# A change to a kernel

A Trainium2 kernel in raw Bass. Each change is traced through the code before it is run; then its result is given, and at the end why.

## The inputs

From the reference program:

~~~python
kernel_name = 'mk_seq_postln_d1_jaxref_r4_a7640d'
_drawn_inputs = setup_inputs
def setup_inputs(seed: int=0):
    np.random.seed(seed)
    _w = jnp.asarray
    def _L0_attn_setup():
        import jax, jax.numpy as jnp
        import numpy as np
        B, S, D, H = (2, 512, 512, 16)
        HD = D // H
        key = jax.random.key(seed)
        kx, kq, kk, kv, ko = jax.random.split(key, 5)
        scale = 1.0 / np.sqrt(D)
        return {'x': jax.random.normal(kx, (B, S, D), dtype=jnp.float32), 'wq': jax.random.normal(kq, (D, D), dtype=jnp.float32) * scale, 'wk': jax.random.normal(kk, (D, D), dtype=jnp.float32) * scale, 'wv': jax.random.normal(kv, (D, D), dtype=jnp.float32) * scale, 'wo': jax.random.normal(ko, (D, D), dtype=jnp.float32) * scale}
    _L0_attn_in = _L0_attn_setup()
    def _L0_ffn_setup():
        import jax, jax.numpy as jnp
        import numpy as np
        RANK = 64
        SCALING = 1.0 / RANK
        TEMPERATURE = 1.0
        key = jax.random.key(seed)
        k_x, k_a, k_b, k_w = jax.random.split(key, 4)
        B_, S, D = (4, 512, 512)
        E, R, O = (8, RANK, 512)
        x = jax.random.normal(k_x, (B_, S, D), dtype=jnp.float32)
        A = jax.random.normal(k_a, (E, R, D), dtype=jnp.float32) * (1.0 / np.sqrt(D))
        Bw = jax.random.normal(k_b, (E, O, R), dtype=jnp.float32) * 0.02
        Wr = jax.random.normal(k_w, (E, D), dtype=jnp.float32) * (1.0 / np.sqrt(D))
        br = jnp.zeros((E,), dtype=jnp.float32)
        return {'x': x, 'A': A, 'B': Bw, 'Wr': Wr, 'br': br}
    _L0_ffn_in = _L0_ffn_setup()
    _d = {'L0_attn_x': _L0_attn_in['x'], 'L0_attn_wq': _L0_attn_in['wq'], 'L0_attn_wk': _L0_attn_in['wk'], 'L0_attn_wv': _L0_attn_in['wv'], 'L0_attn_wo': _L0_attn_in['wo'], 'L0_ffn_A': _L0_ffn_in['A'], 'L0_ffn_B': _L0_ffn_in['B'], 'L0_ffn_Wr': _L0_ffn_in['Wr'], 'L0_ffn_br': _L0_ffn_in['br']}
    _x0 = _d['L0_attn_x']
    _d['L0_attn_x'] = jax.random.normal(jax.random.fold_in(jax.random.key(seed), 1), (4, 1024, 512), dtype=_x0.dtype)
    del _x0
    return _d
def setup_inputs(seed=0):
    import zlib
    import numpy as np
    out = dict(_drawn_inputs(seed))
    spreads = {'L0_ffn_br': (0.0, 0.8)}
    factors = {'L0_ffn_A': 8.0, 'L0_ffn_B': 8.0, 'L0_ffn_Wr': 8.0}
    for name, (base, spread) in spreads.items():
        noise = np.random.default_rng([zlib.crc32(name.encode()), seed]).standard_normal(out[name].shape)
        drawn = base * np.exp(spread * noise) if base else spread * noise
        out[name] = jnp.asarray(drawn.astype(out[name].dtype))
    for name, factor in factors.items():
        out[name] = (out[name] * factor).astype(out[name].dtype)
    return out
~~~

## The kernel

This version passes the check below. Parts that the changes do not touch are left out, as marked.

~~~python
from contextlib import ExitStack
import concourse.bass as bass
from concourse import mybir
def build_attention_lora_moe_block(nc, xT, x, wqT, wkT, wvT, woT, aT, bT, wrT, br, out):
    f32, f32r = mybir.dt.float32, mybir.dt.float32r
    ALU, ACT, AX = mybir.AluOpType, mybir.ActivationFunctionType, mybir.AxisListType
    D, TOK = xT.shape
    B, S, _ = x.shape
    E = br.shape[1]
    R = aT.shape[1] // E
    HD = 32
    H = D // HD
    KT = D // 128
    KB = S // 128
    PAIRS = H // 2
    QUADS = H // 4
    UNITS = 2 * KB
    HALVES = 2 * UNITS
    SLOTS = B * PAIRS
    LAST = SLOTS - 1
    MAXES = 4 * KB
    ADDS = UNITS - 2
    KS = 3 * HD + 2
# ... lines 24 to 35 stand in the diff
        return [(kind, KB * b + first + m) for m in range(n)]
    def expert_pieces(b, fill):
        fill = list(fill)
        some = [len(fill) * (n + 1) // (KB + 2) - len(fill) * n // (KB + 2) for n in range(KB + 2)]
        def take(n):
            return [fill.pop(0) for _ in range(some[n])]
        at = KB * b
        pieces = [("t1", at)] + take(0) + [("lg", at), ("h", at), ("t1", at + 1)] + take(1) + [("t2", at)]
        for t in range(KB):
            if t + 1 < KB:
                pieces += [("lg", at + t + 1), ("h", at + t + 1)]
            pieces += ([("z", at + t)] if t + 1 < KB else [])
            if t + 2 < KB:
                pieces.append(("t1", at + t + 2))
            if t + 1 < KB:
                pieces.append(("t2", at + t + 1))
# ... lines 52 to 58 stand in the diff
            until = total * sum(rooms[:room + 1]) / sum(rooms)
            while n < len(pieces) and (room + 1 == len(rooms) or spent + size[n] / 2 <= until):
                out[-1].append(pieces[n])
# ... lines 62 to 117 stand in the diff
    CLOSING += [("t1", FIRST), ("lg", FIRST), ("h", FIRST), ("t1", FIRST + 1), ("lg", FIRST + 1)]
# ... lines 119 to 127 left out
    NORM, NORMS = {}, []
    for batch in range(B):
        for kind in ("o", "z"):
# ... lines 131 to 136 left out
    def ends(half, kind):
        return [n for k, n in ENDS.get(half, ()) if k == kind]
    ctx = ExitStack()
# ... lines 140 to 158 stand in the diff
        yT, hm, hmT = sb("yT", [128, D]), sb("hm", [128, E * R]), sb("hmT", [128, E * R])
        mxc, mm = sb("mxc", [128, 2, MAXES]), sb("mm", [128, 2, KB])
        mrow = sb("mrow", [2 * KB, 2, 128], f32r)
        ident, ones, rank = sb("ident", [128, 128]), sb("ones", [128, 32]), sb("rank", [128, E])
# ... lines 163 to 167 left out
        eq, eqm, gate = sb("eq", [128, E]), sb("eqm", [128, 1]), sb("gate", [128, E])
        sc, mx, w = [ps(f"sc{i}") for i in range(2)], [ps(f"mx{i}") for i in range(NMX)], [ps(f"w{i}") for i in range(2)]
# ... lines 170 to 177 stand in the diff
        m_loaded = sem("m_loaded")
# ... lines 179 to 185 stand in the diff
        stats_done, mv_done, dev_step, nmr_done = sem("stats_done"), sem("mv_done"), sem("dev_step"), sem("nmr_done")
        y_done, t1_ready, yT_done = sem("y_done"), sem("t1_ready"), sem("yT_done")
        lg_ready, lg_copied, h_ready = sem("lg_ready"), sem("lg_copied"), sem("h_ready")
        nlmax_done, lexp_done, gate_step, hm_done = sem("nlmax_done"), sem("lexp_done"), sem("gate_step"), sem("hm_done")
# ... lines 190 to 196 stand in the diff
        ring = [w[len(ORDER) % 2], mx[0], mx[1], mx[2], sc[0], sc[1], w[1 - len(ORDER) % 2]]
        for n, piece in enumerate(CLOSING):
            late = CLOSING[n - 7] if n > 6 else ORDER[-2] if n == 0 else ORDER[-1] if n == 6 else None
            BANK["last", piece], BEFORE["last", piece] = ring[n % 7], late
        def stack(q, i):
            return (stack0[:, q % 3, :, :], stack1[:, q % 2, :, :])[i]
# ... lines 203 to 213 stand in the diff
            p, k = divmod(v, UNITS)
# ... lines 215 to 218 left out
        def _(sp):
            xT_v = xT.rearrange("(k p) t -> p k t", p=128)
            def load_x(b, c):
# ... lines 222 to 246 stand in the diff
                sp.wait_ge(lo_done, n + 1)
                sp.dma_start(qk_d[b, hi:hi + 2, 128 * g:128 * g + 128, 512 * c:512 * c + 512].rearrange("l d t -> d l t"),
                             split[:, n % 2, :, :].bitcast(f32)).then_inc(qk_stored[n % 2], 16)
            def load_stack(q, i):
                b, h = q // PAIRS, 2 * (q % PAIRS) + i
                for stored in qk_stored:
                    sp.wait_ge(stored, 16 * (2 * (q // 2) + 2))
                free = q - (3, 2)[i]
                if free >= 0:
                    sp.wait_ge(sc_ready, HALVES * (free + 1))
                for n, (k_part, q_part) in enumerate(((K_HI, Q_HI), (K_LO, Q_HI), (K_HI, Q_LO))):
                    sp.dma_start(stack(q, i)[HD * n:HD * n + HD, :, :].bitcast(f32),
                                 qk_d[b, k_part:q_part + 1:q_part - k_part, HD * h:HD * h + HD, :].rearrange("s d t -> d s t")) \
                        .then_inc((loaded0[q % 3], loaded1[q % 2])[i], 16)
            def load_max(q):
                sp.wait_ge(mx_done, TURN["max_t", q] + 1)
                for i in range(2):
                    for a in range(2):
# ... lines 265 to 271 stand in the diff
                    sp.dma_start(spread_s[HD * j:HD * j + HD, :], den_s[HD * j:HD * j + 1, :].rearrange("a (r t) -> a r t", t=16)) \
                        .then_inc(den_spread, 16)
            def store_rec(s):
                sp.wait_ge(rec_done, s + 1)
                sp.dma_start(den_d[s].rearrange("j (r t) -> (j r) t", t=16), spread_s[:, :]).then_inc(rec_stored, 16)
            def load_rden(s):
                sp.wait_ge(rec_stored, 16 * (s + 1))
                for j in range(4):
                    sp.dma_start(den_s[HD * j:HD * j + HD, :], den_d[s, j:j + 1, :].to_broadcast([HD, 512])).then_inc(rden_loaded, 16)
            def store(b, t, n=2):
                sp.wait_ge(out_done, KB * b + t + n)
# ... lines 283 to 307 stand in the diff
                if h == 0:
                    if s + 2 < SLOTS:
# ... lines 310 to 327 stand in the diff
            sp.wait_ge(out_stored, 64 * B + 16)
        @block.gpsimd
        def _(pool):
# ... lines 331 to 335 left out
            pool.memset(mone[:, :], -1.0).then_inc(const_ready, 1)
# ... lines 337 to 359 stand in the diff
                pool.wait_ge(mv_done, group + 1)
                if group:
                    pool.wait_ge(nmr_done, group)
                pool.tensor_tensor(ve[:, 0:n], mv[:, g, 1], eps_s[:, 0:n], ALU.add).then_inc(dev_step, 1)
# ... lines 364 to 400 left out
        @block.tensor
# ... lines 402 to 434 stand in the diff
                                 start=(kt == 0 or only), stop=(kt == KT - 1))
                if kt == KT - 1:
                    done.then_inc(o_ready, 1)
# ... lines 438 to 449 left out
            def lg(n, _, bank):
                pe.wait_ge(yT_done, n + 1)
                for kt in range(KT):
                    done = pe.matmul(bank[:, 0:E], yT[:, 128 * kt:128 * kt + 128], wr_s[:, kt, :], start=(kt == 0), stop=(kt == KT - 1))
                done.then_inc(lg_ready, 1)
# ... lines 455 to 460 stand in the diff
            def t2(n, _, bank):
# ... lines 462 to 464 left out
                done.then_inc(t2_ready, 1)
            def z(n, kt, bank):
                if kt == 0:
                    pe.wait_ge(hmT_done, n + 1)
# ... lines 469 to 480 stand in the diff
                pe.wait_ge(comb_done, q + 1)
                turn = TURN["max_t", q]
                pe.wait_ge(mx_done, turn - NMX + 1)
                pe.transpose(mx[turn % NMX][0:2 * KB, 0:128], mm[:, :, :].rearrange("p i a -> p (i a)"), ident[:, :]).then_inc(mt_ready, 1)
            KIND = {"qk": qk, "v": v, "o": o, "part": part, "t1": t1, "lg": lg, "h": h, "t2": t2, "z": z, "den": den}
            def max_item(g):
                q, m = divmod(g, MAXES)
                i, qb, c = m // (2 * KB), m // 2 % KB, m % 2
                if m % (2 * KB) == 0:
                    pe.wait_ge((loaded0[q % 3], loaded1[q % 2])[i], 48 * (q // (3, 2)[i] + 1))
                if TURN[g] >= NMX:
                    pe.wait_ge(mx_done, TURN[g] - NMX + 1)
                pe.matmul(mx[TURN[g] % NMX][:, :], stack(q, i)[0:3 * HD, 1, 128 * qb:128 * qb + 128],
                          stack(q, i)[0:3 * HD, 0, 512 * c:512 * c + 512], start=True, stop=True).then_inc(mx_ready, 1)
# ... lines 495 to 503 left out
            def out_block(s, kb):
# ... lines 505 to 509 left out
                for c in range(2):
                    for i in range(2):
                        at, head = HD * (2 * c + i), 2 * (s % PAIRS) + i
                        done = pe.matmul(pv[at:at + HD, :], V[:, kb, HD * head:HD * head + HD],
                                         P[:, (UNITS * s + 2 * kb + i) % NP, 512 * c:512 * c + 512],
# ... lines 515 to 521 stand in the diff
                    max_t(n)
# ... lines 523 to 528 left out
            for half in range(HALVES * SLOTS):
# ... lines 530 to 539 stand in the diff
                    out_block(s, (k - 3) // 2)
# ... lines 541 to 546 left out
            for piece in CLOSING:
# ... lines 548 to 551 left out
                else:
                    for c in range(CHUNKS[kind]):
# ... lines 554 to 562 stand in the diff
                    act.wait_ge(add_done, adds_until(unit - NP))
                act.wait_ge(sc_ready, 2 * unit + c + 1)
                act.activation(P[:, unit % NP, 512 * c:512 * c + 512], sc[c][:, :], ACT.Exp).then_inc(exp_done, 1)
# ... lines 566 to 570 left out
            def copy_v(n):
# ... lines 572 to 574 left out
                act.activation(V[:, n % KB, :], BANK["v", n][:, :], ACT.Copy).then_inc(v_done, 1)
            def copy_out(s):
                act.wait_ge(pv_done, KB * (s + 1))
# ... lines 578 to 588 stand in the diff
                    act.wait_ge(m_loaded, 64 * q)
                act.activation(mrow[:, 0, :], mx[TURN["max_t", q] % NMX][0:2 * KB, 0:128], ACT.Copy).then_inc(mhi_done, 1)
# ... lines 591 to 603 left out
            def layer_norm(kind, n):
                b, t = divmod(n, KB)
# ... lines 606 to 614 stand in the diff
                    copy_max(n)
            for half in range(HALVES * SLOTS):
# ... lines 617 to 623 stand in the diff
                for kind, n in ENDS.get(half, ()):
# ... lines 625 to 628 left out
                    elif kind == "t1":
# ... lines 630 to 637 stand in the diff
                    for late in (6, 7):
                        for n in ends(half - late, kind):
# ... lines 640 to 646 stand in the diff
                    if t < 4:
# ... lines 648 to 660 left out
        def _(dve):
            def max_item(g):
                q, m = divmod(g, MAXES)
                dve.wait_ge(mx_ready, g + 1)
                dve.tensor_reduce(mxc[:, q % 2, m:m + 1], mx[TURN[g] % NMX][:, :], AX.X, ALU.max).then_inc(mx_done, 1)
                if m == MAXES - 1:
                    dve.wait_ge(mx_done, TURN[g] + 1)
                    if q:
                        dve.wait_ge(mt_ready, q)
                    dve.tensor_reduce(mm[:, :, :], mxc[:, q % 2, :].rearrange("p (i a c) -> p i a c", i=2, c=2), AX.X,
                                      ALU.max, negate=True).then_inc(comb_done, 1)
            def max_lo(q):
# ... lines 673 to 678 stand in the diff
                                  ALU.subtract).then_inc(lo_done, 1)
            def reciprocal(s):
                dve.wait_ge(den_spread, 64 * (s + 1))
# ... lines 682 to 693 stand in the diff
                                  pv_s[64 * c:64 * c + 64, LAST % 2, :], den_s[64 * c:64 * c + 64, :], ALU.mult).then_inc(norm_done, 1)
# ... lines 695 to 722 left out
            def largest_logit(n, bank):
# ... lines 724 to 730 stand in the diff
                dve.tensor_reduce(lmax[:, :], lsb[:, :], AX.X, ALU.max).then_inc(gate_step, 1)
            def gates(n):
                at = 5 * n
# ... lines 734 to 752 left out
            dve.memset(stack0[3 * HD:KS, :, 0, :].bitcast(f32), 1.0).then_inc(const_ready, 1)
            dve.memset(stack1[3 * HD:KS, :, 0, :].bitcast(f32), 1.0).then_inc(const_ready, 1)
            dve.memset(ones[:, :], 1.0).then_inc(const_ready, 1)
# ... lines 756 to 776 stand in the diff
                        lo_part(n)
# ... lines 778 to 785 left out
                    elif kind == "h":
# ... lines 787 to 793 stand in the diff
            for kind, n in CLOSING:
# ... lines 795 to 801 stand in the diff
                    add_attention(n, bank)
# ... lines 803 to 834 left out
~~~

## The check

Each version is built for the chip and then run in the instruction-level simulator with its race detector on. The run must end, and the outputs must be finite and agree with the reference within bounds. A version can fail by a data race, a semaphore race, a deadlock, NaN or inf, wrong values, a read of memory that it has not written, or a refusal by the build. The simulator fills memory that was never written with NaN and refuses most reads of bytes that still belong to an earlier tile.

## Change 1, to the kernel above

~~~diff
--- before.py
+++ after.py
@@ -24,12 +24,15 @@
     NP, NMX = 6, 3
     LEAD = 4
     MAX_AHEAD = MAXES + 2 * LEAD
+    MAX_AT = 26
     EPS, SCALING = 1e-5, 1.0 / R
     K_HI, K_LO, Q_HI, Q_LO = range(4)
-    QK_OF = ((0, 0), (1, 0), (0, 1), (1, 1))
+    QK_OF = ((0, 0), (0, 1), (1, 0), (1, 1))
+    SLICES = 2 * QUADS
     CHUNKS = {"qk": KT, "v": KT, "o": KT, "part": KT - 1, "h": KT, "z": KT, "t1": 1, "t2": 1, "lg": 1, "den": 1}
-    WEIGHT = {"t1": 2, "t2": 2, "lg": 4, "den": 0}
-    SEGMENTS = ((0, 10), (10, 26), (26, 32))
+    COST = {"qk": 13, "v": 13, "t1": 8, "t2": 8}
+    def cost(kind):
+        return COST.get(kind, 16)
     def qks(b, first, n):
         return [("qk", 16 * b + first + m) for m in range(n)]
     def tiles(kind, b, first, n):
@@ -52,7 +55,7 @@
             pieces += take(t + 2)
         return pieces + fill + [("z", at + KB - 1)]
     def spread(pieces, rooms):
-        size = [WEIGHT.get(kind, 4 * CHUNKS[kind]) for kind, _ in pieces]
+        size = [cost(kind) * CHUNKS[kind] for kind, _ in pieces]
         total, spent, out, n = sum(size), 0, [], 0
         for room in range(len(rooms)):
             out.append([])
@@ -62,56 +65,63 @@
                 spent += size[n]
                 n += 1
         return out
-    PLAN = {}
+    PLAN, FROM, SPLIT_AT = {}, {}, {}
     for batch in range(B):
         at, final = PAIRS * batch, batch + 1 == B
         if batch == 0:
-            PLAN[at] = (qks(0, 8, 1), qks(0, 9, 2), qks(0, 11, 1))
-            PLAN[at + 1] = (qks(0, 12, 1), qks(0, 13, 2), qks(0, 15, 1))
+            PLAN[at], PLAN[at + 1], PLAN[at + 2] = qks(0, 7, 3), qks(0, 10, 3), qks(0, 13, 3)
+            PLAN[at + 3], FROM[at + 3] = qks(1, 0, 1), 25
+            for n in range(3):
+                PLAN[at + 4 + n] = qks(1, 1 + 5 * n, 5)
+            PLAN[at + 7] = tiles("v", 1, 0, 4)
         else:
-            PLAN[at] = (tiles("v", batch, 4, 2), tiles("v", batch, 6, 2) + tiles("o", batch - 1, 0, 1), tiles("o", batch - 1, 1, 1))
-            PLAN[at + 1] = (tiles("o", batch - 1, 2, 2), tiles("o", batch - 1, 4, 3), tiles("o", batch - 1, 7, 1))
-        fill = qks(batch + 1, 0, 14) if not final else []
-        pieces = expert_pieces(batch - 1, fill) if batch else fill
-        rooms = ([2, 3, 1] if batch else [0, 4, 2]) + [2, 3, 1] * 4
-        parts_of = spread(pieces, rooms)
-        for n in range(5):
-            PLAN[at + 2 + n] = tuple(parts_of[3 * n:3 * n + 3])
-        PLAN[at + 7] = (tiles("part", 0, 0, 2), tiles("part", 0, 2, 3), tiles("part", 0, 5, 1)) if final else \
-            (qks(batch + 1, 14, 2), tiles("v", batch + 1, 0, 3), tiles("v", batch + 1, 3, 1))
-    OPENING = qks(0, 0, 4) + tiles("v", 0, 0, 8) + qks(0, 4, 1) + [("max_t", 0)] + qks(0, 5, 3)
-    EARLY, left = {}, MAX_AHEAD
-    for kind, n in tiles("v", 0, 3, 5) + qks(0, 4, 4):
+            PLAN[at] = tiles("v", batch, 4, 4) + tiles("o", batch - 1, 0, 2)
+            PLAN[at + 1] = tiles("o", batch - 1, 2, 6)
+            fill = qks(batch + 1, 0, 13) if not final else []
+            for n, pieces in enumerate(spread(expert_pieces(batch - 1, fill), [1] * 5)):
+                PLAN[at + 2 + n] = pieces
+            PLAN[at + 7] = tiles("part", 0, 0, 6) if final else qks(batch + 1, 13, 3) + tiles("v", batch + 1, 0, 4)
+        if not final:
+            SPLIT_AT[batch + 1] = at + (1 if batch else 3)
+    OPENING = qks(0, 0, 4) + tiles("v", 0, 0, 8) + qks(0, 4, 1) + [("max_t", 0)] + qks(0, 5, 2)
+    EARLY, left = {}, MAXES
+    for kind, n in tiles("v", 0, 3, 5) + qks(0, 4, 1):
         for c in range(CHUNKS[kind]):
-            EARLY[kind, n, c] = min(left, 1 + (c < 3))
+            EARLY[kind, n, c] = min(left, 1 + (c != 1))
             left -= EARLY[kind, n, c]
     AT, ENDS = {}, {}
     ORDER = [piece for piece in OPENING if piece[0] != "max_t"]
     for s in range(SLOTS):
-        for segment, (begin, end) in enumerate(SEGMENTS):
-            pieces = list(PLAN[s][segment])
-            pinned = [("den", s - 1)] if segment == 1 and s else []
-            chunks = [(kind, n, c) for kind, n in pieces for c in range(CHUNKS[kind])]
-            size = [WEIGHT.get(kind, 4) for kind, _, _ in chunks]
-            spent = 0
-            for piece in pinned:
-                AT.setdefault(HALVES * s + begin, []).append((*piece, 0))
-                ENDS.setdefault(HALVES * s + begin, []).append(piece)
-            for (kind, n, c), weight in zip(chunks, size):
-                half = HALVES * s + begin + int((end - begin) * (spent + weight / 2) / sum(size))
-                AT.setdefault(half, []).append((kind, n, c))
-                if c + 1 == CHUNKS[kind]:
-                    ENDS.setdefault(half, []).append((kind, n))
-                spent += weight
-            ORDER += pinned + pieces
+        chunks = [(kind, n, c) for kind, n in PLAN[s] for c in range(CHUNKS[kind])]
+        begin, spent, total = FROM.get(s, 0), 0, sum(cost(kind) for kind, _, _ in chunks)
+        for kind, n, c in chunks:
+            half = HALVES * s + begin + int((HALVES - begin) * (spent + cost(kind) / 2) / total)
+            AT.setdefault(half, []).append((kind, n, c))
+            if c + 1 == CHUNKS[kind]:
+                ENDS.setdefault(half, []).append((kind, n))
+            spent += cost(kind)
+        ORDER += PLAN[s]
+    ITEMS, made = {}, MAXES
+    for half in range(HALVES * SLOTS):
+        until = half + 1 + MAX_AHEAD if half >= HALVES else MAXES + (half + 1) * MAX_AHEAD // HALVES
+        ITEMS[half] = range(made, min(until, MAXES * SLOTS))
+        made = max(made, min(until, MAXES * SLOTS))
+    def second(s):
+        return s % 2 == 1 and (s < PAIRS - 1 or s > PAIRS * (B - 1))
+    def den_at(s):
+        return 10 if second(s) != second(s - 1) or s % PAIRS == 2 else 6
     TURN, turn = {}, 0
-    for step in range(-MAX_AHEAD, HALVES * SLOTS):
-        if step == 0:
-            TURN["max_t", 0], turn = turn, turn + 1
-        if step + MAX_AHEAD < MAXES * SLOTS:
-            TURN[step + MAX_AHEAD], turn = turn, turn + 1
-        if step >= 0 and step % HALVES == SEGMENTS[2][0] and step // HALVES < LAST:
-            TURN["max_t", step // HALVES + 1], turn = turn, turn + 1
+    for g in range(MAXES):
+        TURN[g], turn = turn, turn + 1
+    TURN["max_t", 0], turn = turn, turn + 1
+    for half in range(HALVES * SLOTS):
+        s, h = divmod(half, HALVES)
+        for g in ITEMS[half]:
+            TURN[g], turn = turn, turn + 1
+        if h == MAX_AT and s < LAST:
+            TURN["max_t", s + 1], turn = turn, turn + 1
+        if s and h == den_at(s):
+            TURN["den", s - 1], turn = turn, turn + 1
     TURNS = turn
     FIRST = KB * (B - 1)
     CLOSING = [("part", KB - 2), ("den", LAST), ("part", KB - 1)] + [("o", FIRST + t) for t in range(KB)]
@@ -140,19 +150,26 @@
     with ctx:
         def sb(name, shape, dt=f32):
             return ctx.enter_context(nc.sbuf_tensor(name, shape, dt))
+        def twins(name, shape):
+            with nc.sbuf_tensor(name + "_f", shape, f32) as plain:
+                pass
+            return plain, sb(name, shape, f32r)
         def ps(name):
             return ctx.enter_context(nc.psum_tensor(name, [128, 512], f32))
         def sem(name):
             return ctx.enter_context(nc.semaphore(name))
         qk_d = nc.dram_tensor("qk_parts", (B, 4, D, S), f32).ap()
+        wqk_d = nc.dram_tensor("wqk_parts", (SLICES, 128, 2, KT * 128), f32).ap()
+        wv_d = nc.dram_tensor("wv_parts", (128, 2, KT, D), f32).ap()
         den_d = nc.dram_tensor("den_parts", (SLOTS, 4, 512), f32).ap()
-        wqk_s = sb("wqk_s", [128, 2, 2, KT, 128])
-        wv_s, wo_s, b_s = (sb(n, [128, KT, D]) for n in ("wv_s", "wo_s", "b_s"))
-        a_s, wr_s, br_s = sb("a_s", [128, KT, E * R]), sb("wr_s", [128, KT, E]), sb("br_s", [128, E])
-        xT_s = sb("xT_s", [128, KT, S])
+        wqk_s = sb("wqk_s", [128, 2, 2, KT, 128], f32r)
+        (wide_f, wide), wo_s = twins("wide", [128, 2, KT, D]), sb("wo_s", [128, KT, D])
+        a_s, b_s = wide_f[:, 0, :, :], wide_f[:, 1, :, :]
+        wr_s, br_s = sb("wr_s", [128, KT, E]), sb("br_s", [128, E])
+        xT_f, xT_s = twins("xT_s", [128, 2, KT, S])
         split = sb("split", [128, 2, 2, 512], f32r)
         stack0, stack1 = sb("stack0", [128, 3, 2, S], f32r), sb("stack1", [128, 2, 2, S], f32r)
-        V, P, Psum = sb("V", [128, KB, D]), sb("P", [128, NP, S]), sb("Psum", [128, 2, 2, S])
+        V, P, Psum = sb("V", [128, KB, D]), sb("P", [128, NP, S]), sb("Psum", [128, 2, S])
         attT = sb("attT", [128, KT, S])
         pv_s, den_s, spread_s = sb("pv_s", [128, 2, 512]), sb("den_s", [128, 512]), sb("spread_s", [128, 16])
         r = sb("r", [128, KB, D])
@@ -170,8 +187,11 @@
         pv = ps("pv")
         const_ready, ident_zero = sem("const_ready"), sem("ident_zero")
         x_loaded, r_loaded = [sem(f"x_loaded{i}") for i in range(2)], sem("r_loaded")
+        x_hi, x_lo = sem("x_hi"), sem("x_lo")
+        first_raw, rest_raw, slice_hi, slice_lo, slices_stored = (sem(n) for n in ("first_raw", "rest_raw", "slice_hi", "slice_lo", "slices_stored"))
         wqk_loaded = [sem(f"wqk_loaded{i}") for i in range(2)]
-        wv_loaded, tail_loaded = sem("wv_loaded"), sem("tail_loaded")
+        wv_raw, wv_hi, wv_lo, wv_stored, wv_loaded = (sem(n) for n in ("wv_raw", "wv_hi", "wv_lo", "wv_stored", "wv_loaded"))
+        ab_loaded, tail_loaded = sem("ab_loaded"), sem("tail_loaded")
         qk_ready, hi_done, lo_done, qk_stored = sem("qk_ready"), sem("hi_done"), sem("lo_done"), [sem(f"qk_stored{i}") for i in range(2)]
         v_ready, v_done = sem("v_ready"), sem("v_done")
         loaded0, loaded1 = [sem(f"loaded0_{i}") for i in range(3)], [sem(f"loaded1_{i}") for i in range(2)]
@@ -179,7 +199,7 @@
         mx_ready, mx_done, comb_done = sem("mx_ready"), sem("mx_done"), sem("comb_done")
         mt_ready, mhi_done = sem("mt_ready"), sem("mhi_done")
         sc_ready, exp_done, pv_done, pv_copied = sem("sc_ready"), sem("exp_done"), sem("pv_done"), sem("pv_copied")
-        add_done, den_done, den_copied = sem("add_done"), sem("den_done"), sem("den_copied")
+        add_done, den_done = sem("add_done"), sem("den_done")
         den_spread, rec_done, rec_stored, rden_loaded = sem("den_spread"), sem("rec_done"), sem("rec_stored"), sem("rden_loaded")
         norm_done = sem("norm_done")
         part_ready, part_added, o_ready, o_added = sem("part_ready"), sem("part_added"), sem("o_ready"), sem("o_added")
@@ -190,7 +210,7 @@
         t2_ready, hmT_done, z_ready, z_added = sem("t2_ready"), sem("hmT_done"), sem("z_ready"), sem("z_added")
         out_done, out_stored = sem("out_done"), sem("out_stored")
         FREED_BY = {"qk": lo_done, "v": v_done, "o": o_added, "part": part_added, "h": hm_done, "z": z_added, "t1": yT_done,
-                    "t2": hmT_done, "lg": lg_copied, "den": den_copied}
+                    "t2": hmT_done, "lg": lg_copied}
         BANK, BEFORE = {}, {}
         for n, piece in enumerate(ORDER):
             BANK[piece], BEFORE[piece] = w[n % 2], ORDER[n - 2] if n > 1 else None
@@ -203,11 +223,25 @@
         def tokens(tensor, b, t, n):
             return tensor.rearrange("b s d -> (b s) d")[S * b + 128 * t:S * b + 128 * (t + n), :] \
                 .rearrange("(t p) d -> p t d", p=128)
-        x_tail = xT_s[:, :, :].rearrange("p k (a d) -> p (k a) d", d=D)
+        x_tail = xT_f[:, 0, :, :].rearrange("p k (a d) -> p (k a) d", d=D)
+        att_flat = attT[:, :, :].rearrange("p k t -> p (k t)")
+        def sums(s):
+            if not second(s):
+                return Psum[:, :, :]
+            if s < PAIRS:
+                return r[:, 0:4, :].rearrange("p (i a) d -> p i (a d)", i=2)
+            return xT_f[:, 1, 0:2, :]
+        def raw_slice(j):
+            g, kind = j // 2, j % 2
+            return r[:, KT * kind:KT * kind + KT, 128 * g:128 * g + 128]
+        def slice_parts(j):
+            if j < 2:
+                return [wqk_s[:, j, n, :, :] for n in range(2)]
+            return [att_flat[:, 512 * j:512 * j + 512].bitcast(f32r).rearrange("p (k n) -> p k n", n=128), raw_slice(j).bitcast(f32r)]
         def res(b):
             return x_tail if b + 1 == B else r[:, :, :]
         def den_half(s):
-            return HALVES * (s + 1) + SEGMENTS[1][0]
+            return HALVES * (s + 1) + den_at(s + 1)
         def norm_half(s):
             return HALVES * (s + 2) + 4 if s % PAIRS == 0 else den_half(s) + 8
         def adds_until(v):
@@ -222,25 +256,40 @@
                 if b and c == 0:
                     sp.wait_ge(qk_ready, 16 * b)
                     sp.wait_ge(v_ready, KB * b)
-                sp.dma_start(xT_s[:, :, 512 * c:512 * c + 512], xT_v[:, :, S * b + 512 * c:S * b + 512 * c + 512]) \
-                    .then_inc(x_loaded[c], 16)
+                sp.dma_start(xT_f[:, 1, :, 512 * c:512 * c + 512],
+                             xT_v[:, :, S * b + 512 * c:S * b + 512 * c + 512]).then_inc(x_loaded[c], 16)
             def load_res(b):
                 if b + 1 == B:
                     sp.wait_ge(qk_ready, 16 * B)
                     sp.wait_ge(v_ready, KB * B)
                 elif b:
                     sp.wait_ge(out_stored, 64 * b)
+                else:
+                    sp.wait_ge(den_done, PAIRS - 2)
                 sp.dma_start(res(b), tokens(x, b, 0, KB)).then_inc(r_loaded, 16)
+            def load_raw(part):
+                for kind, source in enumerate((wqT, wkT)):
+                    sp.dma_start(r[:, KT * kind:KT * kind + KT, part], source.rearrange("(k p) n -> p k n", p=128)[:, :, part]) \
+                        .then_inc(rest_raw, 16)
+            def store_slice(j):
+                sp.wait_ge(slice_lo, j + 1)
+                for n, half in enumerate(slice_parts(j)):
+                    sp.dma_start(wqk_d[j, :, n, :].rearrange("p (k n) -> p k n", n=128), half.bitcast(f32)).then_inc(slices_stored, 16)
             def load_weights(j):
-                if j > 1:
-                    sp.wait_ge(qk_ready, 4 * (j - 1))
-                elif j:
-                    sp.wait_ge(x_loaded[0], 16)
-                g = j % QUADS
-                for n, source in enumerate((wqT, wkT)):
-                    sp.dma_start(wqk_s[:, j % 2, n, :, :],
-                                 source.rearrange("(k p) n -> p k n", p=128)[:, :, 128 * g:128 * g + 128]) \
-                        .then_inc(wqk_loaded[j % 2], 16)
+                sp.wait_ge(qk_ready, 2 * (j - 1))
+                if j < SLICES:
+                    sp.wait_ge(slices_stored, 32 * SLICES)
+                sp.dma_start(wqk_s[:, j % 2, :, :, :].bitcast(f32).rearrange("p a k n -> p (a k n)"),
+                             wqk_d[j % SLICES].rearrange("p a n -> p (a n)")).then_inc(wqk_loaded[j % 2], 16)
+            def load_ab(b):
+                sp.wait_ge(v_ready, KB * (b + 1))
+                if b == 1:
+                    sp.wait_ge(wv_stored, 16)
+                for s, d in ((a_s, aT), (b_s, bT)):
+                    sp.dma_start(s, d.rearrange("(k p) n -> p k n", p=128)).then_inc(ab_loaded, 16)
+            def load_wv(b):
+                sp.wait_ge(z_ready, KB * (b - 1))
+                sp.dma_start(wide[:, :, :, :].bitcast(f32), wv_d).then_inc(wv_loaded, 16)
             def store_qk(n):
                 b, g, (kind, c) = n // 16, n % 16 // 4, QK_OF[n % 4]
                 hi = (Q_HI, K_HI)[kind]
@@ -265,7 +314,7 @@
                         sp.dma_start(stack(q, i)[3 * HD + a:3 * HD + a + 1, 1, :].bitcast(f32).rearrange("a (r t) -> a r t", t=128),
                                      mrow[KB * i:KB * i + KB, a, :].bitcast(f32)).then_inc(m_loaded, 16)
             def spread_den(s):
-                sp.wait_ge(den_copied, s + 1)
+                sp.wait_ge(mx_done, TURN["den", s] + 1)
                 if s:
                     sp.wait_ge(rec_done, s)
                 for j in range(4):
@@ -283,25 +332,30 @@
                 sp.dma_start(tokens(out, b, t, n), res(b)[:, t:t + n, :]).then_inc(out_stored, 16)
             load_x(0, 0)
             load_x(0, 1)
-            load_weights(1)
+            sp.wait_ge(x_loaded[0], 16)
+            load_raw(slice(128, D))
             for n in range(4):
                 store_qk(n)
             for q in range(2):
                 for i in range(2):
                     load_stack(q, i)
-            load_weights(2)
+            for j in range(SLICES):
+                store_slice(j)
+            for j in range(2, 4):
+                load_weights(j)
+            sp.wait_ge(wv_lo, KT)
+            sp.dma_start(wv_d, wide[:, :, :, :].bitcast(f32)).then_inc(wv_stored, 16)
             store_qk(4)
             load_max(0)
-            for n in range(5, 8):
+            for n in range(5, 7):
                 store_qk(n)
-            load_weights(3)
             for half in range(HALVES * SLOTS):
                 s, h = divmod(half, HALVES)
                 b, p = divmod(s, PAIRS)
                 for n in ends(half - 2, "qk"):
                     store_qk(n)
-                    if n % 4 == 3 and n // 4 + 2 < QUADS * B:
-                        load_weights(n // 4 + 2)
+                    if n % 2 and n // 2 + 2 < SLICES * B:
+                        load_weights(n // 2 + 2)
                 for n in ends(half - 10, "z"):
                     if n % 2:
                         store(n // KB, n % KB - 1)
@@ -310,18 +364,21 @@
                         load_stack(s + 2, 0)
                     if s and s + 1 < SLOTS:
                         load_stack(s + 1, 1)
-                if h == 2 and p == (1 if b else 2):
-                    if b + 1 < B:
-                        load_x(b + 1, 0)
-                        load_x(b + 1, 1)
-                    else:
-                        load_res(b)
+                if h == 2 and SPLIT_AT.get(b + 1) == s:
+                    load_x(b + 1, 0)
+                    load_x(b + 1, 1)
+                if h == 2 and p == 1 and b + 1 == B:
+                    load_res(b)
+                if h == 24 and p == 0 and b:
+                    load_ab(b)
+                if h == 2 and p == 7 and 0 < b < B - 1:
+                    load_wv(b + 1)
                 if h == 16 and p == 7 and b < B - 1:
                     load_res(b)
                 for after, job in ((1, spread_den), (3, store_rec), (4, load_rden)):
-                    if s and h == SEGMENTS[1][0] + after:
+                    if s and h == den_at(s) + after:
                         job(s - 1)
-                if h == SEGMENTS[2][0] + 1 and s < LAST:
+                if h == MAX_AT + 1 and s < LAST:
                     load_max(s + 1)
             for t, n in NORMS[NORM["z", FIRST]:]:
                 store(B - 1, t, n)
@@ -337,23 +394,28 @@
             pool.memset(eps_s[:, :], EPS).then_inc(const_ready, 1)
             pool.wait_ge(const_ready, CONSTS)
             pool.wait_ge(x_loaded[0], 16)
-            pool.dma_start(wv_s[:, :, :], wvT.rearrange("(k p) n -> p k n", p=128)).then_inc(wv_loaded, 16)
+            pool.dma_start(b_s, wvT.rearrange("(k p) n -> p k n", p=128)).then_inc(wv_raw, 16)
             pool.wait_ge(qk_ready, 5)
-            for s, d in ((wo_s, woT), (a_s, aT), (b_s, bT), (wr_s, wrT)):
+            for s, d in ((wo_s, woT), (wr_s, wrT)):
                 pool.dma_start(s[:, :, :], d.rearrange("(k p) n -> p k n", p=128)).then_inc(tail_loaded, 16)
             pool.dma_start(br_s[:, :], br.to_broadcast([128, E])).then_inc(tail_loaded, 16)
             def add(s, k):
                 unit, i = UNITS * s + k, k % 2
                 pool.wait_ge(exp_done, 2 * unit + 2)
                 if k < 4:
-                    if s > 1:
-                        pool.wait_ge(den_done, s - 1)
-                    pool.tensor_tensor(Psum[:, s % 2, i, :], P[:, (unit - 2) % NP, :], P[:, unit % NP, :],
-                                       ALU.add).then_inc(add_done, 1)
+                    if k == 2:
+                        before = [q for q in range(s) if second(q) == second(s)]
+                        if before:
+                            pool.wait_ge(den_done, before[-1] + 1)
+                        if s == 1:
+                            pool.wait_ge(slices_stored, 32 * SLICES)
+                        if s == PAIRS * (B - 1) + 1:
+                            pool.wait_ge(qk_ready, 16 * B)
+                            pool.wait_ge(v_ready, KB * B)
+                    pool.tensor_tensor(sums(s)[:, i, :], P[:, (unit - 2) % NP, :], P[:, unit % NP, :], ALU.add).then_inc(add_done, 1)
                 else:
                     pool.wait_ge(add_done, ADDS * s + k - 3)
-                    pool.tensor_tensor(Psum[:, s % 2, i, :], Psum[:, s % 2, i, :], P[:, unit % NP, :],
-                                       ALU.add).then_inc(add_done, 1)
+                    pool.tensor_tensor(sums(s)[:, i, :], sums(s)[:, i, :], P[:, unit % NP, :], ALU.add).then_inc(add_done, 1)
             def deviation(group):
                 first, n = NORMS[group]
                 g = slice(first, first + n)
@@ -402,33 +464,43 @@
         def _(pe):
             def begin(piece, last):
                 late = BEFORE["last", piece] if last else BEFORE[piece]
-                if late:
+                if late and late[0] == "den":
+                    pe.wait_ge(rec_done, LAST + 4)
+                elif late:
                     pe.wait_ge(FREED_BY[late[0]], late[1] + 1)
                 return BANK["last", piece] if last else BANK[piece]
+            def three(bank, weights, moving, kt):
+                for n, (i, j) in enumerate(((0, 0), (0, 1), (1, 0))):
+                    done = pe.matmul(bank[:, :], weights[i], moving[j], start=(kt == 0 and n == 0), stop=(kt == KT - 1 and n == 2))
+                return done
             def qk(n, kt, bank):
-                (kind, c), j = QK_OF[n % 4], n // 4
-                if kt == 0:
-                    pe.wait_ge(x_loaded[c], 16 * (n // 16 + 1))
-                    if n % 4 == 0:
-                        pe.wait_ge(wqk_loaded[j % 2], 32 * (j // 2 + 1))
-                done = pe.matmul(bank[:, :], wqk_s[:, j % 2, kind, kt, :], xT_s[:, kt, 512 * c:512 * c + 512],
-                                 start=(kt == 0), stop=(kt == KT - 1))
+                (kind, c), j, b = QK_OF[n % 4], n // 2, n // 16
+                if b == 0 or kt == 0:
+                    pe.wait_ge(x_lo, 2 * KT * b + KT * c + (KT if b else kt + 1))
+                if kt == 0 and n % 2 == 0:
+                    if j < 2:
+                        pe.wait_ge(slice_lo, j + 1)
+                    else:
+                        pe.wait_ge(wqk_loaded[j % 2], 16 * (j // 2))
+                done = three(bank, [wqk_s[:, j % 2, i, kt, :] for i in range(2)],
+                             [xT_s[:, i, kt, 512 * c:512 * c + 512] for i in range(2)], kt)
                 if kt == KT - 1:
                     done.then_inc(qk_ready, 1)
             def v(n, kt, bank):
-                kb = n % KB
+                b, kb = divmod(n, KB)
                 if kt == 0:
-                    pe.wait_ge(x_loaded[kb // 4], 16 * (n // KB + 1))
-                    if n == 0:
-                        pe.wait_ge(wv_loaded, 16)
-                done = pe.matmul(bank[:, :], xT_s[:, kt, 128 * kb:128 * kb + 128], wv_s[:, kt, :],
-                                 start=(kt == 0), stop=(kt == KT - 1))
+                    pe.wait_ge(x_lo, 2 * KT * b + KT * (kb // 4 + 1))
+                    if b > 1:
+                        pe.wait_ge(wv_loaded, 16 * (b - 1))
+                if n == 0:
+                    pe.wait_ge(wv_lo, kt + 1)
+                done = three(bank, [xT_s[:, i, kt, 128 * kb:128 * kb + 128] for i in range(2)], [wide[:, i, kt, :] for i in range(2)], kt)
                 if kt == KT - 1:
                     done.then_inc(v_ready, 1)
             def o(n, kt, bank, only=False):
                 t = n % KB
                 if kt == 0 and n == 0:
-                    pe.wait_ge(tail_loaded, 80)
+                    pe.wait_ge(tail_loaded, 48)
                 if t == 0:
                     pe.wait_ge(norm_done, 2 * PAIRS * (n // KB + 1))
                 done = pe.matmul(bank[:, :], attT[:, kt, 128 * t:128 * t + 128], wo_s[:, kt, :],
@@ -455,6 +527,7 @@
             def h(n, kt, bank):
                 if kt == 0:
                     pe.wait_ge(yT_done, n + 1)
+                    pe.wait_ge(ab_loaded, 32 * min(n // KB + 1, B - 1))
                 done = pe.matmul(bank[:, :], yT[:, 128 * kt:128 * kt + 128], a_s[:, kt, :], start=(kt == 0), stop=(kt == KT - 1))
                 if kt == KT - 1:
                     done.then_inc(h_ready, 1)
@@ -469,12 +542,15 @@
                 done = pe.matmul(bank[:, :], hmT[:, 128 * kt:128 * kt + 128], b_s[:, kt, :], start=(kt == 0), stop=(kt == KT - 1))
                 if kt == KT - 1:
                     done.then_inc(z_ready, 1)
-            def den(s, _, bank):
+            def den(s, _, bank=None):
+                if bank is None:
+                    bank = mx[TURN["den", s] % NMX]
+                    pe.wait_ge(mx_done, TURN["den", s] - NMX + 1)
                 pe.wait_ge(add_done, ADDS * (s + 1))
                 for c in range(2):
                     for i in range(2):
                         at = HD * (2 * c + i)
-                        done = pe.matmul(bank[at:at + HD, :], ones[:, :], Psum[:, s % 2, i, 512 * c:512 * c + 512],
+                        done = pe.matmul(bank[at:at + HD, :], ones[:, :], sums(s)[:, i, 512 * c:512 * c + 512],
                                          start=True, stop=True)
                 done.then_inc(den_done, 1)
             def max_t(q):
@@ -515,7 +591,7 @@
                                          start=(kb == 0), stop=(kb == KB - 1))
                 done.then_inc(pv_done, 1)
             pe.wait_ge(const_ready, CONSTS)
-            early = iter(range(MAX_AHEAD))
+            early = iter(range(MAXES))
             for piece in OPENING:
                 kind, n = piece
                 if kind == "max_t":
@@ -530,10 +606,12 @@
                 unit, c = divmod(half, 2)
                 s, k = divmod(unit, UNITS)
                 score(unit, c)
-                if half + MAX_AHEAD < MAXES * SLOTS:
-                    max_item(half + MAX_AHEAD)
-                if half % HALVES == SEGMENTS[2][0] and s < LAST:
+                for g in ITEMS[half]:
+                    max_item(g)
+                if half % HALVES == MAX_AT and s < LAST:
                     max_t(s + 1)
+                if s and half % HALVES == den_at(s):
+                    den(s - 1, 0)
                 if c == 1 and k == 1 and s:
                     out_block(s - 1, KB - 1)
                 if c == 1 and k % 2 == 1 and k >= 3:
@@ -554,9 +632,23 @@
                         KIND[kind](n, c, bank)
         @block.scalar
         def _(act):
-            for n, source in enumerate((wqT, wkT)):
-                act.dma_start(wqk_s[:, 0, n, :, :], source.rearrange("(k p) n -> p k n", p=128)[:, :, 0:128]) \
-                    .then_inc(wqk_loaded[0], 16)
+            for kind, source in enumerate((wqT, wkT)):
+                act.dma_start(r[:, KT * kind:KT * kind + KT, 0:128], source.rearrange("(k p) n -> p k n", p=128)[:, :, 0:128]) \
+                    .then_inc(first_raw, 16)
+            def x_high(b, m):
+                c, kt = divmod(m, KT)
+                act.wait_ge(x_loaded[c], 16 * (b + 1))
+                act.activation(xT_s[:, 0, kt, 512 * c:512 * c + 512], xT_f[:, 1, kt, 512 * c:512 * c + 512],
+                               ACT.Copy).then_inc(x_hi, 1)
+            def slice_high(j):
+                if j < 2:
+                    act.wait_ge(first_raw, 32)
+                else:
+                    act.wait_ge(rest_raw, 32)
+                act.activation(slice_parts(j)[0], raw_slice(j), ACT.Copy).then_inc(slice_hi, 1)
+            def wv_high(kt):
+                act.wait_ge(wv_raw, 16)
+                act.activation(wide[:, 0, kt, :], wide_f[:, 1, kt, :], ACT.Copy).then_inc(wv_hi, 1)
             def exp(unit, c):
                 if c == 0 and unit >= NP:
                     act.wait_ge(pv_done, (unit - NP) // 2 + 1)
@@ -578,11 +670,6 @@
                 if s > 1:
                     act.wait_ge(norm_done, 2 * (s - 1))
                 act.activation(pv_s[:, s % 2, :], pv[:, :], ACT.Copy).then_inc(pv_copied, 1)
-            def copy_den(s, bank):
-                act.wait_ge(den_done, s + 1)
-                if s:
-                    act.wait_ge(norm_done, 2 * s)
-                act.activation(den_s[:, :], bank[:, :], ACT.Copy).then_inc(den_copied, 1)
             def copy_max(q):
                 act.wait_ge(mt_ready, q + 1)
                 if q:
@@ -606,9 +693,19 @@
                 act.wait_ge(nmr_done, NORM[kind, n] + 1)
                 act.activation(res(b)[:, t, :], res(b)[:, t, :], ACT.Identity, bias=nmr[:, t:t + 1],
                                scale=rstd[:, t:t + 1]).then_inc(out_done if kind == "z" else y_done, 1)
+            slice_high(0)
+            for m in range(2 * KT):
+                x_high(0, m)
+            slice_high(1)
             for kind, n in OPENING:
                 if kind == "qk":
                     hi_part(n)
+                    if n == 1:
+                        for kt in range(KT):
+                            wv_high(kt)
+                    elif n == 3:
+                        for j in range(2, SLICES):
+                            slice_high(j)
                 elif kind == "v":
                     copy_v(n)
                 else:
@@ -617,7 +714,7 @@
                 unit, c = divmod(half, 2)
                 s, k = divmod(unit, UNITS)
                 exp(unit, c)
-                if half % HALVES == SEGMENTS[2][0] and s < LAST:
+                if half % HALVES == MAX_AT and s < LAST:
                     copy_max(s + 1)
                 if c == 1 and k == 1 and s:
                     copy_out(s - 1)
@@ -630,8 +727,9 @@
                         copy_yT(n, BANK[kind, n])
                     elif kind == "t2":
                         copy_hmT(n, BANK[kind, n])
-                    elif kind == "den":
-                        copy_den(n, BANK[kind, n])
+                b, m = s // PAIRS, half % HALVES - 10
+                if SPLIT_AT.get(b + 1) == s and m >= 0 and m % 2 == 0 and m // 2 < 2 * KT:
+                    x_high(b + 1, m // 2)
                 for n in ends(half - 2, "lg"):
                     softmax_sum(n)
                 for kind in ("o", "z"):
@@ -640,7 +738,6 @@
                             if n % 2:
                                 layer_norm(kind, n - 7 + late)
             copy_out(LAST)
-            copy_den(LAST, BANK["last", ("den", LAST)])
             for kind, n in CLOSING:
                 t = n % KB
                 if kind == "t1":
@@ -673,6 +770,23 @@
                 dve.wait_ge(mhi_done, q + 1)
                 dve.tensor_tensor(mrow[:, 1, :], mx[TURN["max_t", q] % NMX][0:2 * KB, 0:128], mrow[:, 0, :].bitcast(f32),
                                   ALU.subtract).then_inc(mx_done, 1)
+            def x_low(b, m):
+                c, kt = divmod(m, KT)
+                at = slice(512 * c, 512 * c + 512)
+                dve.wait_ge(x_hi, 2 * KT * b + m + 1)
+                dve.tensor_tensor(xT_s[:, 1, kt, at], xT_f[:, 1, kt, at], xT_s[:, 0, kt, at].bitcast(f32), ALU.subtract).then_inc(x_lo, 1)
+            def slice_low(j):
+                high, low = slice_parts(j)
+                dve.wait_ge(slice_hi, j + 1)
+                dve.tensor_tensor(low, raw_slice(j), high.bitcast(f32), ALU.subtract).then_inc(slice_lo, 1)
+            def wv_low(kt):
+                dve.wait_ge(wv_hi, kt + 1)
+                dve.tensor_tensor(wide[:, 1, kt, :], wide_f[:, 1, kt, :], wide[:, 0, kt, :].bitcast(f32), ALU.subtract).then_inc(wv_lo, 1)
+            def copy_den(s):
+                dve.wait_ge(den_done, s + 1)
+                if s:
+                    dve.wait_ge(norm_done, 2 * s)
+                dve.tensor_copy(den_s[:, :], mx[TURN["den", s] % NMX][:, :]).then_inc(mx_done, 1)
             def lo_part(n):
                 dve.wait_ge(hi_done, n + 1)
                 dve.tensor_tensor(split[:, n % 2, 1, :], BANK["qk", n][:, :], split[:, n % 2, 0, :].bitcast(f32),
@@ -682,12 +796,13 @@
                 if s:
                     dve.wait_ge(rec_stored, 16 * s)
                 dve.reciprocal(spread_s[:, :], spread_s[:, :]).then_inc(rec_done, 1)
-            def last_normalise(c):
+            def last_normalise(c, bank):
                 p = PAIRS - 1
-                dve.wait_ge(den_copied, SLOTS)
                 if c == 0:
+                    dve.wait_ge(den_done, SLOTS)
+                    dve.wait_ge(norm_done, 2 * LAST)
                     for n in range(4):
-                        dve.reciprocal(den_s[:, 128 * n:128 * n + 128], den_s[:, 128 * n:128 * n + 128]).then_inc(rec_done, 1)
+                        dve.reciprocal(den_s[:, 128 * n:128 * n + 128], bank[:, 128 * n:128 * n + 128]).then_inc(rec_done, 1)
                     dve.wait_ge(rec_done, LAST + 4)
                     dve.wait_ge(pv_copied, SLOTS)
                 dve.tensor_tensor(attT[64 * (p % 2):64 * (p % 2) + 64, p // 2, 512 * c:512 * c + 512],
@@ -724,7 +839,7 @@
                 at = 5 * n
                 dve.wait_ge(lg_ready, n + 1)
                 if n == 0:
-                    dve.wait_ge(tail_loaded, 80)
+                    dve.wait_ge(tail_loaded, 48)
                 dve.tensor_tensor(lsb[:, :], bank[:, 0:E], br_s[:, :], ALU.add).then_inc(lg_copied, 1)
                 dve.wait_ge(lg_copied, n + 1)
                 dve.tensor_reduce(nlmax[:, :], lsb[:, :], AX.X, ALU.max, negate=True).then_inc(nlmax_done, 1)
@@ -756,21 +871,36 @@
             for e in range(E):
                 dve.memset(rank[:, e:e + 1], float(E - e)).then_inc(const_ready, 1)
             dve.wait_ge(const_ready, CONSTS)
-            early = iter(range(MAX_AHEAD))
+            early = iter(range(MAXES))
+            slice_low(0)
+            for m in range(2 * KT):
+                x_low(0, m)
+            slice_low(1)
             for kind, n in OPENING:
                 for c in range(CHUNKS.get(kind, 0)):
                     for _ in range(EARLY.get((kind, n, c), 0)):
                         max_item(next(early))
                 if kind == "qk":
                     lo_part(n)
+                    if n == 1:
+                        for kt in range(KT):
+                            wv_low(kt)
+                    elif n == 3:
+                        for j in range(2, SLICES):
+                            slice_low(j)
                 if kind == "max_t":
                     max_lo(n)
             for half in range(HALVES * SLOTS):
                 s, h = divmod(half, HALVES)
-                if half + MAX_AHEAD < MAXES * SLOTS:
-                    max_item(half + MAX_AHEAD)
-                if h == SEGMENTS[2][0] and s < LAST:
+                for g in ITEMS[half]:
+                    max_item(g)
+                if h == MAX_AT and s < LAST:
                     max_lo(s + 1)
+                if s and h == den_at(s):
+                    copy_den(s - 1)
+                b, m = s // PAIRS, h - 11
+                if SPLIT_AT.get(b + 1) == s and m >= 0 and m % 2 == 0 and m // 2 < 2 * KT:
+                    x_low(b + 1, m // 2)
                 for kind, n in ENDS.get(half - 1, ()):
                     bank = BANK[kind, n]
                     if kind == "qk":
@@ -787,7 +917,7 @@
                         masked(n, bank)
                 for n in ends(half - 3, "lg"):
                     gates(n)
-                if s and h == SEGMENTS[1][0] + 3:
+                if s and h == den_at(s) + 3:
                     reciprocal(s - 1)
             for t in ends(HALVES * SLOTS - 1, "part"):
                 add_part(t, BANK["part", t])
@@ -795,7 +925,7 @@
                 bank = BANK["last", (kind, n)]
                 if kind == "den":
                     for c in range(2):
-                        last_normalise(c)
+                        last_normalise(c, bank)
                 elif kind == "part":
                     add_part(n, bank)
                 elif kind == "o":
~~~

### Trace

1. Hunks in order.
- Constants: SEGMENTS goes, MAX_AT=26 arrives. QK_OF is reordered so that one weight slice serves two consecutive qk pieces. SLICES=8.
- Plan: PLAN becomes one list per slot, and the opening shrinks to qk 0..6. EARLY covers 32 items. ITEMS is added, and TURN now includes den.
- Buffers: `wide`, xT_s and wqk_s hold high/low halves. DRAM wqk_d and wv_d are added. Psum is halved, with sums(s) borrowing r and xT_f.
- Semaphores: x_hi, x_lo, first_raw, rest_raw, slice_hi, slice_lo, slices_stored, wv_raw, wv_hi, wv_lo, wv_stored and ab_loaded are added; den_copied goes.
- SP: load_raw, store_slice, load_weights per slice, load_ab, load_wv, and a new issue order.
- Pool: wv goes to b_s, and sums(s) gets guards.
- PE: `three`, new qk/v waits, den in an mx bank. ACT: high halves. DVE: low halves and copy_den.

2. Sizes: B=4, KB=8, PAIRS=8, QUADS=4, UNITS=16, HALVES=32, SLOTS=32, MAXES=32, MAX_AHEAD=40. The changed SBUF per partition was 8192 (wqk) + 24576 (wv, wo, b) + 8192 (a) + 16384 (xT) + 16384 (Psum) = 73728. It is now 8192 + 16384 + 8192 + 32768 + 8192 = 73728. No growth.

3. Does the opening max stream come out even? EARLY gives 2, 1, 2, 2 for each four-chunk piece. v3 to v6 take 28, v7 takes 2, 1, 1, for 32 in all, and qk4 takes 0. `("max_t", 0)` follows with TURN 32. Consistent.

4. Do PE and DVE agree with TURN in the main loop? Per half, TURN takes the ITEMS, then max_t at 26, then den at den_at (6 or 10). PE runs max_item, max_t, den; DVE runs max_item, max_lo, copy_den. The orders match, and DVE alone supplies the printed mx_done increments.

5. Batch 0 split. ACT runs slice_high(0), eight x_high, slice_high(1); DVE follows with the matching low halves. PE qk(0) waits `x_lo` at kt+1 and `slice_lo` at 1. qk(2) has j=1 and waits slice_lo 2. `x_low` reads xT_f[:, 1] and writes the same bytes as xT_s[:, 1], element on element, after x_hi, so every input byte is written first.

6. Slices 2 to 7. ACT handles them after hi_part(3), waiting rest_raw 32, which SP's load_raw issues before its first store_qk. DVE writes lows after lo_part(3). SP's store_slice(j) waits slice_lo j+1. Sixteen DMAs bring slices_stored to 256 = 32*SLICES, and only that total is waited on. No partial-count ambiguity there.

7. Now the refill of wqk_s, slot by slot. Slice j serves qk 2j and 2j+1. The PE wait is:
`pe.wait_ge(wqk_loaded[j % 2], 16 * (j // 2))` for j ≥ 2.
So qk4 (j=2) needs wqk_loaded[0] ≥ 16, qk6 (j=3) needs wqk_loaded[1] ≥ 16, qk8 (j=4) needs wqk_loaded[0] ≥ 32, and qk10 (j=5) needs wqk_loaded[1] ≥ 32.
Each `load_weights(j)` is one DMA adding 16.

8. Who issues each load? Before the main loop SP has `for j in range(2, 4): load_weights(j)`, giving j=2 and j=3. Then come the wv_d store, `store_qk(4)`, `load_max(0)`, and
`for n in range(5, 7): store_qk(n)`
with no load in it; the following `load_weights(3)` is a removed line. In the main loop the issue is
`if n % 2 and n // 2 + 2 < SLICES * B: load_weights(n // 2 + 2)`
under `for n in ends(half - 2, "qk")`.

9. Which n come through that loop? ENDS is filled only from PLAN, and PLAN[0] is `qks(0, 7, 3)`, so qk 7, 8, 9. The first odd n is 7, which loads slice 7//2+2 = 5. The next is 9, which loads 6. Slice 4 would need n=5, but qk5 is in OPENING and its store lies outside the loop. So is load_weights(4) issued anywhere? The SP text from `load_x(0, 0)` to the main loop is printed without a gap, and the old ACT loads of wqk_s are removed. No printed line issues it.

10. Trips by hand in slot 0. Twelve chunks of equal cost fall at int(32*(i+0.5)/12). qk7 has i=0..3, ending at half 9; qk8 starts at i=4, half 12. SP at half 11 stores qk7 and runs load_weights(5): qk_ready ≥ 8 is met once qk7 is finished, so wqk_loaded[1] goes to 32. At half 12 PE begins qk(8) with kt=0, n%2==0, j=4, and waits wqk_loaded[0] ≥ 32. That semaphore holds 16, from slice 2 only.

11. Can a later load of even parity release it? Slice 6 is next, under n=9 at two halves after qk9 ends. There SP first does store_qk(9), whose `sp.wait_ge(lo_done, n + 1)` needs DVE's low part of qk9, and load_weights(6) itself waits qk_ready ≥ 10. Both need qk8 and qk9, which PE issues after the blocked wait. The cycle closes: PE waits for SP, SP waits for PE. PE's queue is in program order, so scores and max items stop too, and ACT and DVE dry up behind it.

12. Was the older code's count consistent? There slices held both kinds for four qk: load 2 after qk3, load 3 after qk 5..7, load 4 from n=11 in the loop. The new stride of two needs loads after n=1, 3, 5, 7, and the third is the one absent. The disagreement is real.

13. Remaining places, briefly. load_ab(1) waits v_ready 16 and wv_stored before overwriting `wide`. load_wv(2) waits z_ready 8, and batch 2's v waits wv_loaded 16. sums(1) in r waits slices_stored 256; load_res(0) waits den_done 6, which covers sums(5). sums(25) in xT_f waits qk_ready 64 and v_ready 32. den_s is rewritten after norm_done 2*s. These close.

14. Weighing: one certain fault, on every schedule, in slot 0 before any output is stored. The weight slice for qk 8 and 9 of batch 0 is never fetched, and PE waits for a count of 32 that stays at 16. Nothing found earlier stops the run with a race or bad read. The forecast is a hang at half 12 of slot 0. The unprinted Pool and ACT lines are the remaining places for such a load, and no printed line points there.

Verdict before the run: it deadlocks (chance of passing: 3 in 100).

### Result

The version deadlocked.

~~~text
DeadlockException: Deadlock detected!
simulate(): machine quiescent with 26 timeline(s) still parked — deadlock:
  core 0 I-11669: parked on SemWait { wait: SyncWait { sync_type: semaphore, id: 139, ant_name: Some("sc_ready"), wait_mode: sem_ge_imm, wait_value: Some(14), wait_reg: None }, receive_overhead_ns: 8 }
  core 0 I-130: parked on SemWait { wait: SyncWait { sync_type: semaphore, id: 125, ant_name: Some("qk_stored1"), wait_mode: sem_ge_imm, wait_value: Some(64), wait_reg: None }, receive_overhead_ns: 0 }
  core 0 I-1313: parked on SemWait { wait: SyncWait { sync_type: semaphore, id: 140, ant_name: Some("exp_done"), wait_mode: sem_ge_imm, wait_value: Some(14), wait_reg: None }, receive_overhead_ns: 8 }
  core 0 I-15728: parked on SemWait { wait: SyncWait { sync_type: semaphore, id: 134, ant_name: Some("mx_ready"), wait_mode: sem_ge_imm, wait_value: Some(49), wait_reg: None }, receive_overhead_ns: 7 }
[cut]
~~~

## Trying a fix

Two faults meet in slot 0. I-130 matches SP in `load_stack(2, 0)`: `qk_stored1` must reach 16 * (2 * 1 + 2) = 64, the stores of qk 1, 3, 5, 7. The changed `OPENING` ends at qk 6, so qk 7 is stored at half 11, while this load still stands at half 0, ahead of it in SP's own stream. Step 10 missed that. Steps 8 to 10 rightly find slice 4 unloaded; `sc_ready` 14, `exp_done` 14 and `mx_ready` 49 all need half 13, so PE stops in half 12. The message is cut before PE's line. A repair must load stack 2 after qk 7's store and before max item 64 at half 26, and load slice 4 after qk 5. Moving the loads keeps the shorter opening, which restoring qk 7 there would undo.

~~~diff
--- before.py
+++ after.py
@@ -350,4 +350,5 @@
             for n in range(5, 7):
                 store_qk(n)
+            load_weights(4)
             for half in range(HALVES * SLOTS):
                 s, h = divmod(half, HALVES)
@@ -360,5 +361,5 @@
                     if n % 2:
                         store(n // KB, n % KB - 1)
-                if h == 0:
+                if h == (0 if s else 12):
                     if s + 2 < SLOTS:
                         load_stack(s + 2, 0)
~~~

`load_weights(4)` waits for `qk_ready` 6, which the opening supplies, and raises `wqk_loaded[0]` to 32 for qk 8. At half 12 both `qk_stored` counts can reach 64, and stack 2 arrives before half 26 needs it. Later quads are stored before their slots ask for them. No buffer grows. The main risk is another fault in the later batches, where `wide`, `r` and `xT_f` are shared and neither blocked stream has yet run. Chance of passing: 77 in 100.

The patched version passed the check.

The pass confirms that the two hunks together end the hang and that the check finds no further fault in the later batches, which the forecast feared; the patched version was not run on a chip. No run tested either hunk alone. The patch cures both faults and keeps the shorter opening.

## Why change 1 failed

The deciding rule comes from the code: one queue cannot pass a wait whose increment it issues later, and a count never added is never reached. Either fault alone hangs the run. Before the change, `OPENING` held qk 7 and SP stored it before the main loop, and each weight slot served four qk pieces, so load 4 was issued in the loop after qk 11. A chip would hang as well, by the same waits (not run).

The trace in hindsight. Steps 8 and 9 found one of the two faults: `load_weights(4)` is indeed missing. Step 10 rightly stops PE at half 12, but the trace missed the other hang, which SP meets first.

Step 10 is false where it says "SP at half 11 stores qk7 and runs load_weights(5)" and "wqk_loaded[1] goes to 32". SP is parked at half 0, and `wqk_loaded[1]` stays 16.

Step 11 is false: "PE waits for SP, SP waits for PE". SP waits for its own later store of qk 7, and never reaches `store_qk(9)`.

Step 14 is false: "one certain fault". There are two, and the patched version has neither. Step 14's doubt about unprinted lines is settled by the failing run: PE stops in half 12, where qk 8 waits for slice 4, so no left-out line loads it in time.

To carry over. When pieces move from a prologue into a loop, recount for each queue the stores issued before every wait on them, and list for each index which call, before or inside the loop, issues its load.
